# A change to a kernel

A Trainium2 kernel in Tile. Each change is traced through the code before it is run; then its result is given, and at the end why.

## The inputs

From the reference program:

~~~python
kernel_name = 'mk_gnn_resnorm_d2_gnn_r16_06e600'
~~~

The reference program's inputs, by name, type and shape:

~~~text
x: float32 [3125, 128]
src: int32 [100000]
dst: int32 [100000]
L0_gnn_W_self1: float32 [128, 128]
L0_gnn_W_neigh1: float32 [128, 128]
L0_gnn_b1: float32 [128]
L0_gnn_W_self2: float32 [128, 128]
L0_gnn_W_neigh2: float32 [128, 128]
L0_gnn_b2: float32 [128]
L1_gnn_W_pre0: float32 [256, 128]
L1_gnn_b_pre0: float32 [128]
L1_gnn_W_post0: float32 [1664, 128]
L1_gnn_b_post0: float32 [128]
L1_gnn_W_lin0: float32 [128, 128]
L1_gnn_b_lin0: float32 [128]
L1_gnn_ln_w0: float32 [128]
L1_gnn_ln_b0: float32 [128]
L1_gnn_W_pre1: float32 [256, 128]
L1_gnn_b_pre1: float32 [128]
L1_gnn_W_post1: float32 [1664, 128]
L1_gnn_b_post1: float32 [128]
L1_gnn_W_lin1: float32 [128, 128]
L1_gnn_b_lin1: float32 [128]
L1_gnn_ln_w1: float32 [128]
L1_gnn_ln_b1: float32 [128]
~~~

## The kernel

This version passes the check below. Parts that the changes do not touch are left out, as marked.

~~~python
import heapq
from contextlib import ExitStack
import numpy as np
import concourse.bass as bass
import concourse.tile as tile
from concourse import mybir
from concourse._compat import with_exitstack
F32 = mybir.dt.float32
F16 = mybir.dt.float16
BF16 = mybir.dt.bfloat16
F8 = mybir.dt.float8e4
I32 = mybir.dt.int32
I16 = mybir.dt.int16
AF = mybir.ActivationFunctionType
OP = mybir.AluOpType
AX = mybir.AxisListType
PS = bass.MemoryType.PSUM
N = 3125
E = 100000
F = 128
P = 128
NT = 25
TP = 125
LP = N - (NT - 1) * P
GN = 5
NB = 5
RUN = 256
BLK = 800
EL = 64
CAP = 40
CC = CAP + 3
KS = (40, 23, 21, 20, 19, 18, 17, 17, 16, 16, 15, 15, 14, 14, 13, 13, 12, 12, 12, 11, 11, 10, 9, 8, 7)
GC = 10
EU = 32
LOW = -60000.0
ROOT = 11.3138
MAGIC = 12582912.0
def flat(ap, offset, dims):
    return bass.AP(tensor=ap.tensor, offset=ap.offset + offset, ap=dims)
def free(ap):
    n = 1
    for s in ap.shape[1:]:
        n *= s
    return n
class Timeline:
    def __init__(self):
        self.heap, self.n, self.now, self.t, self.loaded, self.last, self.cold = [], 0, 0.0, 0.0, 0.0, None, 3.4
        self.free, self.used, self.parked, self.events = {}, {}, {}, {}
        self.log = []
    def op(self, engine, name, a, k):
        out = k["out"] if "out" in k else a[0]
        if "dma" in name:
            if "indirect" in name:
                cost, delay = 1.05, 3.0
            else:
                cost, delay = 0.46, 1.8 + out.size() * 4 / 360e3
                engine = "dge"
# ... lines 58 to 67 left out
        if engine == "pe":
            cost = 0.01 + n * 0.00042 * (4 if name == "matmul" and src[1].dtype == F32 else 1)
        elif engine == "act":
            cost = 0.06 + max(n, free(src[0])) * 0.00083 + (0.05 if "scale" in k and hasattr(k["scale"], "shape") else 0)
        elif engine == "dve":
            n = max(n, free(src[0])) if src else n
# ... lines 74 to 85 left out
    def engine(self, key, eng):
        class Engine:
            def __getattr__(_, name):
                method = getattr(eng, name)
                def call(*a, **k):
                    r = method(*a, **k)
                    self.op(key, name, a, k)
                    return r
                return call
        return Engine()
    def push(self, at, gen):
        self.n += 1
        heapq.heappush(self.heap, (at, self.n, gen))
    def add(self, gen, at=None):
        self.push(max(self.t, self.loaded) if at is None else at, gen)
    def take(self, key, most):
        if self.used.get(key, 0) >= most or self.parked.get(key):
            yield key
        else:
            self.used[key] = self.used.get(key, 0) + 1
    def give(self, *keys):
        for key in keys:
            if self.parked.get(key):
                self.push(self.t, self.parked[key].pop(0))
            else:
                self.used[key] -= 1
    def set(self, *event, at=None):
        self.events[event] = self.t if at is None else at
        for gen in self.parked.pop(event, []):
            self.push(self.events[event], gen)
    def wait(self, *event):
        if event not in self.events:
            yield event
        elif self.events[event] > self.t:
            yield self.events[event] - self.t
    def run(self, until=None):
        while self.heap and (until is None or until not in self.events):
# ... lines 123 to 131 left out
        assert until is None or until in self.events, (until, self.parked)
        assert until is not None or not any(self.parked.values()), self.parked
@with_exitstack
def tile_gnn(ctx: ExitStack, tc: tile.TileContext, I, out, dbg=None):
# ... lines 136 to 138 left out
    tl = Timeline()
    pe, act, dve, pool_, dma = (tl.engine(k, e) for k, e in (("pe", nc.tensor), ("act", nc.scalar), ("dve", nc.vector),
                                                            ("pool", nc.gpsimd), ("sp", nc.sync)))
    def pool(name, bufs=1, space=None, stack=ctx, side=None):
        kw = {} if space is None else {"space": space}
        if space in (None, PS):
            kw["reuse_waits"] = "tile"
        if side is not None:
            kw["side"] = side
        return stack.enter_context(tc.tile_pool(name=name, bufs=bufs, **kw))
    def tt(o, a, b, op):
        dve.tensor_tensor(o, a, b, op=op)
    def ts(o, a, s1, op0, s2=None, op1=None):
        if op1 is None:
            dve.tensor_scalar(o, a, s1, None, op0=op0)
        else:
            dve.tensor_scalar(o, a, s1, s2, op0=op0, op1=op1)
    def stt(o, a, s, b, op0, op1):
        dve.scalar_tensor_tensor(o, a, s, b, op0=op0, op1=op1)
    def at(ap):
        return bass.IndirectOffsetOnAxis(ap=ap, axis=0)
    def scatter(o, index, v, before):
        pool_.memset(spacer, 0.0)
        st = pool_.indirect_dma_start(out=o, out_offset=at(index), in_=v, in_offset=None)
        for b in before:
            tc.declare_no_dep(st.ins, b.ins, reason="other rows")
        before.append(st)
    def after(reader, scatters):
        for b in scatters:
            tc.add_manual_dep(reader.ins, b.ins.name,
                              mybir.DependencyInfo(mybir.DependencyClass.Sync, mybir.DependencyReason.DATA),
                              reason="rows of every scatter")
    def rows(t):
        return slice(t * TP, (t + 1) * TP)
    def row(ap):
        return ap.rearrange("(o f) -> o f", o=1)
# ... lines 175 to 179 left out
    wk = pool("wkS", 2, stack=sage2_, side="right")
    s1p = pool("s1p", stack=sage1_, side="right")
    oh = pool("oh", 3, stack=sage1_, side="right")
    A = pool("big", stack=bigx).tile([P, NT, N + 3], F8, name="A")
# ... lines 184 to 187 left out
    start = keep.tile([TP, NT], F32, name="start")
    deg = keep.tile([TP, NT], F32, name="deg")
    degc = keep.tile([TP, NT], F32, name="degc")
    rdeg = keep.tile([TP, NT], F32, name="rdeg")
    rdegx = keep.tile([TP, NT], F32, name="rdegx")
    rdegh = keep.tile([TP, NT], F32, name="rdegh")
    offk = keep.tile([TP, NT], F32, name="offk")
    stci = keep.tile([TP, NT], I32, name="stci")
    flg = const.tile([P, 8], F32, name="flg")
    ell = s2p.tile([TP, EL, NT], I16, name="ell")
    elr_ = s2p.tile([TP, EL * NT // 2], I32, name="elr")
    elr = elr_[:, :10 * EL].rearrange("p (b g k) -> p b g k", b=2, g=5)
    hp = s2p.tile([TP, 2, NT, F], F16, name="hp")
    xp = s2p.tile([TP, 2, NT, F], F16, name="xp")
    Bsb = [s2p.tile([P, 13, P], F8, name=f"Bs{i}") for i in range(3)]
    xT = s1p.tile([F, N], F32, name="xT")
    S2 = [s1p.tile([P, TP, 2, 2, 2], BF16, name="S2", bufs=3) for t in range(NB)]
    nD = [dram.tile([2, TP, GN], F32, name=f"nD{t}") for t in range(NB)]
    oD = [dram.tile([TP, F], F32, name=f"oD{t}") for t in range(NT)]
    BD = [dram.tile([P, NT * P], F8, name=f"BD{t}") for t in range(NT)]
    jp = ep.tile([P, P], I32, name="jp", bufs=1)
    th = const.tile([TP, NB], F32, name="th")
    thm = const.tile([TP, NB], F32, name="thm")
    iotaB = const.tile([P, P], BF16, name="iotaB")
    kth = const.tile([TP, GN + 1], F32, name="kth")
    cnt = const.tile([TP, CAP + 1], F32, name="cnt")
    pidx = ep.tile([P, 1], I32, name="pidx", bufs=1)
    kk = const.tile([TP, EL], F32, name="kk")
    ones = const.tile([P, P], F32, name="ones")
    ident = const.tile([P, P], F32, name="ident")
    identB = const.tile([P, P], BF16, name="identB")
    eps = const.tile([P, 1], F32, name="eps")
    spacer = const.tile([1, 1], F32, name="spacer")
    tri = const.tile([P, P], BF16, name="tri")
    onesB = const.tile([TP, TP], BF16, name="onesB")
    lowB = const.tile([TP, TP], BF16, name="lowB")
    onerow = const.tile([P, 1], F32, name="onerow")
    def iota(o, pattern, base=0, step=0):
        pool_.iota(o, pattern=pattern, base=base, channel_multiplier=step, allow_small_or_imprecise_dtypes=True)
# ... lines 227 to 253 left out
    nxt = ep.tile([TP, 1], I32, name="nxt", bufs=1)
    blk = ep.tile([TP, NB], F32, name="blk", bufs=1)
    blki = ep.tile([TP, NB], I32, name="blki", bufs=1)
    gs = ep.tile([TP, NB], F32, name="gs", bufs=1)
    gsi = ep.tile([TP, NB], I32, name="gsi", bufs=1)
    runs = {}
    def everywhere(v, o, op, k=P, name="ps1"):
        diag = ep.tile([TP, TP], F32, name="diag")
        ts(diag, ident[:TP, :TP], v, OP.mult)
        yield from tl.take("pd", 1)
        ps = psM.tile([P, TP], F32, name="pd")
        pe.matmul(ps[:k], ones[:TP, :k], diag, start=True, stop=True)
        op(o, ps[:k])
        tl.give("pd")
    def index():
        dstP = ep.tile([TP, BLK], I32, name="rowt", bufs=1)
# ... lines 270 to 272 left out
        samp = ep.tile([TP, 1], F32, name="samp", bufs=1)
        dve.tensor_copy(samp, dstP[:, 0:1])
        lt = ep.tile([TP, max(BLK, NB * TP)], BF16, name="junk", bufs=1)[:, :NB * TP].rearrange("p (b q) -> p b q", q=TP)
# ... lines 276 to 281 left out
        for t in range(NB):
            c = slice(t, t + 1)
            r = ep.tile([TP, BLK], I32, name="rowt", bufs=1)
            pool_.indirect_dma_start(out=r, out_offset=None, in_=dstrows, in_offset=at(blki[:, c]))
            yield 1.0
            junk = ep.tile([TP, max(BLK, NB * TP)], BF16, name="junk", bufs=1)[:, :BLK]
            sg = ep.tile([TP, 1], F32, name="sg")
# ... lines 289 to 296 left out
            for nm in ("dst", "src"):
                v = ep.tile([TP, RUN], I32, name="run_" + nm)
# ... lines 299 to 303 left out
        dstP = ep.tile([TP, BLK], I32, name="rowt", bufs=1)
# ... lines 305 to 307 left out
        v = ep.tile([TP, max(BLK, NB * TP)], BF16, name="junk", bufs=1)[:, :BLK]
# ... lines 309 to 312 left out
    def keys(t):
        dstR, srcR = runs.pop(t)
        e = [TP, RUN]
        dloc = ep.tile(e, F32, name="dloc")
        ts(dloc, dstR, th[:, t:t + 1], OP.subtract)
        hi = ep.tile(e, F32, name="hi", bufs=1)
        ts(hi, srcR, -62.0, OP.add, 0.008, OP.mult)
        ts(hi, hi, MAGIC, OP.add, -MAGIC, OP.add)
        lo = ep.tile(e, BF16, name="lo")
        stt(lo, hi, -125.0, srcR, OP.mult, OP.add)
        bad = ep.tile(e, F32, name="bad", bufs=1)
# ... lines 324 to 326 left out
        key = ep.tile(e, BF16, name="key")
# ... lines 328 to 331 left out
        pk = psM.tile([P, 4, P], BF16, name="pd")
# ... lines 333 to 340 left out
        sgn = ep.tile([TP, GN + 1], F32, name="sgn")
        junk = ep.tile([TP, RUN], BF16, name="junk2", bufs=1)
# ... lines 343 to 345 left out
        nd = ep.tile([TP, 2, GN], F32, name="nd")
# ... lines 347 to 353 left out
        nr = ep.tile([GN, 2, TP], F32, name="nr")
# ... lines 355 to 357 left out
        pn = psM.tile([TP, 2, GN], F32, name="pd")
# ... lines 359 to 380 left out
        w = wk.tile(d, F32, name="ew1", bufs=1)
        v = wk.tile(d, F32, name="ew2", bufs=1)
# ... lines 383 to 388 left out
    def pow2(bound, name):
        b = const.tile([P, 1], F32, name=name + "_b")
        ts(b, bound, 1e-25, OP.max, 1e25, OP.min)
        u = const.tile([P, 1], I32, name=name + "_u")
        ts(u, b.bitcast(I32), 23, OP.logical_shift_right)
        s = const.tile([P, 1], F32, name=name + "_s")
        v = const.tile([P, 1], I32, name=name + "_v")
        ts(v, u, -1.0, OP.mult, 268.0, OP.add)
        ts(s.bitcast(I32), v, 23, OP.logical_shift_left)
        r = const.tile([P, 1], F32, name=name + "_r")
# ... lines 399 to 401 left out
    def colnorm(w, name, pn):
        sq = wk.tile([P, F], F32, name="sq", bufs=3)
        act.square(sq, w)
        pe.matmul(pn, ones, sq, start=True, stop=True)
        m = const.tile([P, 1], F32, name=name + "_m")
        dve.tensor_reduce(m, pn, axis=AX.X, op=OP.max)
        act.sqrt(m, m)
        return m
    W, brow = {}, {}
    for n in ("L0_gnn_W_self1", "L0_gnn_W_neigh1", "L0_gnn_W_self2", "L0_gnn_W_neigh2"):
        W[n] = s2p.tile([F, F], F32, name=n)
    for n in ("L0_gnn_b1", "L0_gnn_b2"):
        brow[n] = s2p.tile([1, F], F32, name=n)
    sx, sh = [], []
    xv = I["x"].rearrange("(s p) f -> p s f", p=TP)
    def load_x(c):
        x = ep.tile([TP, 5, F], F32, name="x_sb")
        for a, b in ((0, 112), (112, TP)):
            dma.dma_start(x[a:b], xv[a:b, c * 5:(c + 1) * 5])
        return x
    def scales():
        xm = ep.tile([TP, 5], F32, name="xm", bufs=1)
# ... lines 424 to 428 left out
        bb = ep.tile([P, F], F32, name="bb", bufs=1)
# ... lines 430 to 436 left out
        xm1 = ep.tile([TP, 1], F32, name="xm1", bufs=1)
        dve.tensor_reduce(xm1, xm, axis=AX.X, op=OP.max)
        xmax = const.tile([P, 1], F32, name="xmax")
# ... lines 440 to 446 left out
        for k in ("L0_gnn_W_self1", "L0_gnn_W_neigh1"):
            yield from tl.take("pd", 1)
            pn = psM.tile([P, F], F32, name="pd")
# ... lines 450 to 452 left out
        hb = const.tile([P, 1], F32, name="hb")
        tt(hb, nrm[0], nrm[1], OP.add)
        ts(hb, hb, ROOT, OP.mult)
        bm = const.tile([P, 1], F32, name="bm")
# ... lines 457 to 460 left out
    def split_x(c):
# ... lines 462 to 469 left out
        for j0, m in ((0, 4), (4, 1)):
            yield from tl.take("pd", 1)
            px = psM.tile([F, 4, TP], F32, name="pd")
# ... lines 473 to 479 left out
    def build():
        for b in range(NT * NB):
# ... lines 482 to 484 left out
            o = oh.tile([P, 20, P], BF16, name="o")
# ... lines 486 to 494 left out
    def columns(b, o):
        yield from tl.take("pa", 2)
        pa = psA.tile([P, 5, P], F32, name="pa")
# ... lines 498 to 507 left out
    def sage_agg(c, tab, pg, then, name):
        tiles = list(range(c * 4, min(c * 4 + 4, NT)))
        n = len(tiles) * TP
        for s in range(NT):
            for q in range(2):
                pe.matmul(pg[:, :n], tab[:, q, s], A[:TP, s, c * 500:c * 500 + n],
                          start=s == 0 and q == 0, stop=s == NT - 1 and q == 1)
            yield
        g = wk.tile([F, 500], F32, name="aggT")
        act.copy(g[:, :n], pg[:, :n])
        tl.give("pg")
        tl.set(name, c)
        for j, t in enumerate(tiles):
            yield from then(g[:, rows(j)], t)
        tl.give("aggT")
    def sage1():
        for c in range(5):
            yield from tl.wait("xp", c)
        for c in range(7):
            yield from tl.wait("A", min(20 * (c + 1), 125) - 1)
            yield from tl.wait("deg", min(c * 4 + 3, NT - 1) // 5)
            yield from tl.take("aggT", 2)
            yield from tl.take("pg", 1)
            tl.add(sage_agg(c, xp, psM.tile([F, 500], F32, name="pg"), sage1_post, "agg1"))
            yield from tl.wait("agg1", c)
    def sage1_post(g, t):
        yield from tl.take("p1", 1)
        p1 = psM.tile([TP, F], F32, name="p1")
# ... lines 536 to 538 left out
        p2 = psM.tile([TP, F], F32, name="p2")
        pe.matmul(p2, g, W["L0_gnn_W_neigh1"], start=True, stop=True)
        yield
        o2 = wk.tile([P, F], F32, name="z", bufs=3)[:TP]
# ... lines 543 to 546 left out
        h = wk.tile([P, F], F32, name="x1", bufs=3)[:TP]
# ... lines 548 to 551 left out
    def sage1_self2(h, t):
        act.activation(hp[:, 0, t], h, AF.Copy, scale=sh[0][:TP, 0:1])
        yield from tl.take("p2", 1)
        p3 = psM.tile([F, TP], F32, name="p2")
        pe.transpose(p3, h, ident[:TP, :TP])
        yield
        hT = wk.tile([P, F], F32, name="xTt", bufs=3)[:, :TP]
# ... lines 559 to 563 left out
        p4 = psM.tile([TP, F], F32, name="p1")
# ... lines 565 to 568 left out
        o1 = wk.tile([P, F], F32, name="o1", bufs=3)[:TP]
# ... lines 570 to 574 left out
    iD = dram.tile([NT * P, CC], I32, name="iD")
    rank = keep.tile([TP, NT], I32, name="rank")
    six = keep.tile([P, NT, CC], I32, name="six")
    kmax = keep.tile([P, NT], F32, name="kmax")
# ... lines 579 to 594 left out
    def order():
# ... lines 596 to 623 left out
        rc = keep.tile([TP, NT], F32, name="rc")
        dve.tensor_reduce(rc, other.rearrange("p k t -> p t k"), axis=AX.X, op=OP.add)
        yield
        sv0 = keep.tile([TP, 1, NT], I16, name="sv0")
# ... lines 628 to 649 left out
        for o, m in ((tot, onesB), (pre, lowB)):
            for t0 in range(0, NT, 12):
                n = min(12, NT - t0)
                yield from tl.take("pd", 1)
                pr = psd["pd"].tile([TP, 12 * (CAP + 1)], F32, name="pd")
# ... lines 655 to 658 left out
        run = keep.tile([TP, 2, CAP + 1], F32, name="run")
# ... lines 660 to 673 left out
        zi = keep.tile([NT * P - N, CC], I32, name="zi")
# ... lines 675 to 685 left out
    sent = {"i": [], "x": [], "o": []}
    def make_B():
        k = 0
        for t in range(NT):
            yield from tl.wait("A", t * 5 + 4)
            for s0, s1 in ((0, 13), (13, NT)):
                yield from tl.take("B", 1)
                a = wk.tile([P, 13, TP], F8, name="As")
# ... lines 694 to 697 left out
                for s in range(s0, s1, 4):
                    n = min(4, s1 - s)
                    yield from tl.take("pd", 1)
                    pd = psd["pd"].tile([P, 4, TP], F32, name="pd")
# ... lines 702 to 716 left out
    def first():
        for b in range(NB):
            yield from tl.wait("ell", b)
        for t in range(NT):
            yield from tl.wait("hp", t)
        yield from tl.wait("sorted")
        yield from tl.take("B", 1)
        tl.set("first")
# ... lines 725 to 730 left out
    fast = ExitStack()
    wtp = pool("wtp", stack=fast)
    T = wtp.tile([P, 2, NT, 3 * F], F16, name="T")
    WX = [wtp.tile([F, 3 * F], F32, name=f"WX{l}") for l in range(2)]
    WF = wtp.tile([F, 4, 3, F], F32, name="WF")
    bX = [wtp.tile([1, 2 * F], F32, name=f"bX{l}") for l in range(2)]
    lnw = [wtp.tile([P, F], F32, name=f"lnw{l}") for l in range(2)]
    lnb = [wtp.tile([P, F], F32, name=f"lnb{l}") for l in range(2)]
    wpx = ExitStack()
    wpp = pool("wpp", 1, stack=wpx)
    psc = ExitStack()
    psC = pool("psC", 1, PS, stack=psc)
# ... lines 743 to 745 left out
    xD = [dram.tile([N, F], F32, name=f"xD{l}") for l in range(2)]
    gD = [dram.tile([N, 7 * F], F32, name="gD0"), dram.tile([N, 4 * F], F32, name="gD1")]
    wD = [[dram.tile([F, 3 * F], F32, name=f"wxD{l}"), dram.tile([F, 12 * F], F32, name=f"wfD{l}"),
           dram.tile([1, 2 * F], F32, name=f"bxD{l}")] for l in range(2)]
    has = keep.tile([TP, NT], F32, name="has")
    avg = const.tile([P, 1], F32, name="avg")
    ravg = const.tile([P, 1], F32, name="ravg")
    nrm, sT = [], [None, None]
    def lowest():
        low = wpp.tile([1, 2, 2 * F], F16, name="low")
        pool_.memset(low[:, 0], LOW)
        pool_.memset(low[:, 1], 0.0)
        for q in range(2):
            dma.dma_start(T[TP:TP + 1, q, :, F:], low[:, q:q + 1].to_broadcast([1, NT, 2 * F]))
        yield
    def logs():
        ts(has, deg, 0.0, OP.is_gt)
        lg = keep.tile([TP, NT], F32, name="lg")
        lgs = keep.tile([TP, 2], F32, name="lgs")
# ... lines 765 to 767 left out
        psL = psC.tile([P, 2], F32, name="pd")
# ... lines 769 to 776 left out
    def weights():
        for l in range(2):
# ... lines 779 to 782 left out
            wl = wpp.tile([F, F], F32, name="wl")
            dma.dma_start(wl, I[f"L1_gnn_W_lin{l}"])
            bpo = wpp.tile([F, 1], F32, name="bpo")
            dma.dma_start(bpo, I[f"L1_gnn_b_post{l}"].rearrange("(f o) -> f o", o=1))
            bl = wpp.tile([1, F], F32, name="bl")
# ... lines 788 to 792 left out
            pw = psC.tile([F, 4, F], F32, name="pw")
            nrm.append(colnorm(wx[:, 2 * F:], f"n3{l}", pw[:, 0]))
            tl.give("pw")
            tb = const.tile([P, 1], F32, name=f"tb{l}")
            if l == 0:
                ts(tb, nrm[0], ROOT, OP.mult)
            else:
                junk = wk.tile([P, F], F32, name="sq", bufs=3)
                tb2 = const.tile([P, 1], F32, name="tb2")
# ... lines 802 to 809 left out
            for b0 in range(0, 13, 4):
                n = min(4, 13 - b0)
                wp = wpp.tile([F, 4, F], F32, name="wp")
# ... lines 813 to 815 left out
                pw = psC.tile([F, 4, F], F32, name="pw")
# ... lines 817 to 819 left out
                wt = wpp.tile([F, 4, F], F32, name="wt")
# ... lines 821 to 824 left out
                pw = psC.tile([F, 4, F], F32, name="pw")
# ... lines 826 to 828 left out
                for j in range(n):
                    b = b0 + j
                    o = wx[:, F:2 * F] if b == 0 else wf[:, (0, 2, 3, 1)[(b - 1) % 4], (b - 1) // 4]
                    act.copy(o, pw[:, j])
                tl.give("pw")
                yield
                if b0 == 0:
                    yield from tl.take("pw", 1)
                    pw = psC.tile([F, 4, F], F32, name="pw")
# ... lines 838 to 847 left out
    def sage2():
        for c in range(7):
            yield from tl.take("aggT", 2)
            yield from tl.take("pg", 2)
            tl.add(sage_agg(c, hp, psC.tile([F, 500], F32, name="pg", bufs=2), sage2_post, "agg2"))
            yield from tl.wait("agg2", c)
    def layernorm(z, o, w, b, wk, n=P):
        st = wk.tile([P, 6], F32, name="bn", bufs=4)[:n]
        dve.bn_stats(st, z)
        mv = wk.tile([P, 2], F32, name="mv", bufs=4)[:n]
        dve.bn_aggr(mv, st)
        yield
        sd = wk.tile([P, 1], F32, name="sd", bufs=4)[:n]
        act.activation(sd, mv[:, 1:2], AF.Sqrt, bias=eps[:n, 0:1])
        yield
        dve.reciprocal(sd, sd)
        if w is None:
            ts(o, z, mv[:, 0:1], OP.subtract, sd[:, 0:1], OP.mult)
        else:
            stt(o, z, mv[:, 0:1], w, OP.subtract, OP.mult)
            stt(o, o, sd[:, 0:1], b, OP.mult, OP.add)
    def sage2_post(g, t):
        yield from tl.take("z", 3)
        o1 = wk.tile([P, F], F32, name="o1", bufs=3)[:TP]
        dma.dma_start(o1, oD[t])
        yield
        yield from tl.take("p2", 1)
        p2 = psC.tile([TP, F], F32, name="p2")
        pe.matmul(p2, g, W["L0_gnn_W_neigh2"], start=True, stop=True)
        z = wk.tile([P, F], F32, name="z", bufs=3)[:TP]
        stt(z, p2, rdegh[:, t:t + 1], o1, OP.mult, OP.add)
        tl.give("p2")
        tl.add(table0(z, t))
    def table0(z, t):
        x1 = wk.tile([P, F], F32, name="x1", bufs=3)[:TP]
        yield from layernorm(z, x1, None, None, wk, TP)
        if "x1" in dbg:
            dma.dma_start(dbg["x1"][rows(t)], x1)
        dma.dma_start(gD[0][rows(t), 6 * F:], x1)
        yield
        yield from tl.wait("WX", 0)
        yield from tl.take("pT", 1)
        pT = psC.tile([F, TP], F32, name="pT")
        pe.transpose(pT, x1, ident[:TP, :TP])
        yield
        xTt = wk.tile([P, F], F32, name="xTt", bufs=3)[:, :TP]
        act.copy(xTt, pT)
        tl.give("pT")
        yield
        yield from tl.take("pc", 1)
        pc = psC.tile([TP, 3 * F], F32, name="pc")
        pe.matmul(pc, xTt, WX[0], start=True, stop=False)
# ... lines 900 to 902 left out
        xs = wk.tile([P, F], F32, name="xs", bufs=3)[:TP]
        act.activation(xs, xj, AF.Copy, scale=sT[0][0][:TP, 0:1])
        dma.dma_start(xD[0][rows(t)], xs)
        cp = wk.tile([P, 2 * F], F32, name="cp", bufs=3)[:TP]
# ... lines 907 to 913 left out
    def fill(xs, s0, n, wk, bufs):
        t = slice(s0, s0 + n)
        sq = wk.tile([P, n, F], F32, name="sq", bufs=bufs)[:TP]
# ... lines 917 to 927 left out
    def second():
        for t in range(NT):
            yield from tl.wait("T", t)
        yield from tl.wait("weights")
        yield from tl.wait("six")
        yield from tl.wait("BD", NT - 1)
        tl.set("second")
    for g in (lowest(), logs(), weights(), sage2(), second()):
        tl.add(g, tl.now)
    tl.run(("second",))
# ... lines 938 to 940 left out
    gp = pool("gp", 3, stack=fast)
    bp = pool("bp", 2, stack=fast)
    wk = pool("wk", 2, stack=fast)
    psB = pool("psB", 2, PS, stack=fast)
    psS = pool("psS", 1, PS, stack=fast)
    psQ = pool("psQ", 1, PS, stack=fast)
    rD = [dram.tile([P, 2 * F], F32, name=f"rD{i}") for i in range(NT)]
    sD = [dram.tile([P, 3 * F], F32, name=f"sD{i}") for i in range(NT)]
    fint = keep.tile([P, 1], I32, name="fint")
    hasS = keep.tile([P, NT], F32, name="hasS")
    ampS = keep.tile([P, NT], F32, name="ampS")
    attS = keep.tile([P, NT], F32, name="attS")
    def scalars():
        kov = keep.tile([P, NT], F32, name="kov")
        tt(kov, six[:, :, CAP], kmax, OP.is_gt)
        dve.tensor_reduce(flg[:, 4:5], kov, axis=AX.X, op=OP.max)
        fsum = keep.tile([P, 1], F32, name="fsum")
        dve.tensor_reduce(fsum, flg, axis=AX.X, op=OP.add)
        yield from tl.take("pt", 1)
        psF = psQ.tile([P, 1], F32, name="pt")
        pe.matmul(psF, ones, fsum, start=True, stop=True)
        ts(fint, psF, 1.0, OP.min)
        tl.give("pt")
        yield
        dve.tensor_copy(attS, six[:, :, CAP + 2])
        ts(hasS, attS, 0.0, OP.is_gt)
        ts(attS, attS, 1.0, OP.max)
# ... lines 968 to 975 left out
    def layer(l):
        si = sT[l][1]
        f1 = keep.tile([TP, NT], F32, name=f"f1_{l}")
        f2 = keep.tile([TP, NT], F32, name=f"f2_{l}")
        f3 = keep.tile([P, NT], F32, name=f"f3_{l}")
        f3n = keep.tile([P, NT], F32, name=f"f3n_{l}")
        def factors():
            ts(f1, rdeg, si[:TP, 0:1], OP.mult)
            ts(f2, f1, si[:TP, 0:1], OP.mult, 65536.0, OP.mult)
            yield from tl.wait("scalars")
            ts(f3, hasS, si[:, 0:1], OP.mult)
            ts(f3n, f3, -1.0, OP.mult)
            tl.set(l, "factors")
        def rows_B():
            for t in range(NT):
                yield from tl.wait("BD", t)
                yield from tl.take("Bt", 2)
                b = bp.tile([P, NT * P], F8, name="Bt")
                dma.dma_start(b, BD[t])
                st["B", t] = b
                tl.set(l, "Bt", t)
                yield 0
        def tiles():
            for s in range(NT):
                yield from tl.wait(l, "T", s)
            for t in range(NT):
# ... lines 1002 to 1004 left out
                m = wk.tile([P, 4, F], F32, name="m")
                acc = [bp.tile([P, 4, 2 * F], F32, name=f"acc{k}", bufs=1) for k in range(2)]
                for s0 in range(0, NT, 4):
                    n = min(4, NT - s0)
                    yield from tl.take("pb", 2)
                    pb = psB.tile([P, 4, 2 * F], F32, name="pb")
# ... lines 1011 to 1018 left out
                    if s0 == 0:
                        yield from tl.take("ps", 1)
                        ps = psS.tile([P, 2 * F], F32, name="ps")
# ... lines 1022 to 1028 left out
            tl.set(l, "tiles")
        def most(s0, n, pb, accs, m):
            acc = accs[s0 // 4 % 2]
            if s0 < 8:
# ... lines 1033 to 1042 left out
        def moments(t, ps, m):
            e2 = wk.tile([P, 2, F], F32, name="e2")[:TP]
# ... lines 1045 to 1056 left out
        def gathers():
            for i in range(NT):
                k0 = 0
                parts = -(-KS[i] // GC)
                for c in range(parts):
                    n = -(-(KS[i] - k0) // (parts - c))
                    yield from tl.take("g", 3)
                    g = gp.tile([P, GC, F], F32, name="g")
                    for k in range(n):
                        q = pool_.indirect_dma_start(out=g[:, k, :], out_offset=None, in_=xD[l],
                                                     in_offset=at(six[:, i, k0 + k:k0 + k + 1]))
                        if l and i == k0 == k == 0:
                            after(q, sent["x"])
                    k0 += n
                    tl.add(reduce(i, c, parts, g, n))
                    yield -3.0
        def reduce(i, c, parts, g, n):
            if c == 0:
                st["r", i] = wk.tile([P, 2, F], F32, name="r")
            r = st["r", i]
            o = r if c == 0 else wk.tile([P, 2, F], F32, name="r2", bufs=1)
            v = g[:, :n].rearrange("p k f -> p f k")
# ... lines 1079 to 1083 left out
            if c == parts - 1:
                dma.dma_start(rD[i], st.pop(("r", i)).rearrange("p a f -> p (a f)"))
                tl.add(tail(i), tl.stored)
            yield
        def loads():
            for t in range(NT):
                yield from tl.wait(l, "g", t)
            w = 7 * F if l == 0 else 4 * F
            for i in range(NT):
                yield from tl.take("v", 5)
                if i % 5 < 3:
                    v = wk.tile([P, 7 * F], F32, name="v", bufs=3)
                else:
                    v = bp.tile([P, 4, 2 * F], F32, name=f"acc{i % 5 - 3}", bufs=1).rearrange("p a f -> p (a f)")[:, :7 * F]
                pool_.indirect_dma_start(out=v[:, :w], out_offset=None, in_=gD[l],
                                         in_offset=at(six[:, i, CAP + 1:CAP + 2]))
                if l:
                    dma.dma_start(v[:, w:], sD[i])
                st["v", i] = v
                tl.set(l, "v", i, at=tl.loaded)
                yield -3.0
        def tail(i):
            yield from tl.wait(l, "v", i)
            yield from tl.wait(l, "factors")
            yield from tl.take("tail", 4)
            v = st.pop(("v", i))
            u = wk.tile([P, 2, F], F32, name="u", bufs=4)
            dma.dma_start(u.rearrange("p a f -> p (a f)"), rD[i])
# ... lines 1112 to 1117 left out
            tt(v[:, :F], v[:, :F], c, OP.add)
            if l == 0 and "st" in dbg:
                dma.dma_start(dbg["st"][i][:, :2 * F], v[:, :2 * F])
                dma.dma_start(dbg["st"][i][:, 2 * F:], u_)
                dma.dma_start(dbg["six"][i], six[:, i])
            yield
            yield from tl.take("pt", 1)
            pt = psQ.tile([F, 4, P], F32, name="pt")
            for j, a in enumerate((v[:, :F], v[:, F:2 * F], u[:, 0], u[:, 1])):
                pe.transpose(pt[:, j], a, ident)
            yield
            yield from tl.take("mt", 2)
            mt = wk.tile([F, 4, P], F32, name="mt")
            act.copy(mt, pt)
            tl.give("pt")
            yield
            yield from tl.wait("WF", l)
            yield from tl.take("pq", 2)
            pq = psQ.tile([P, 3, F], F32, name="pq", bufs=2)
            for j in range(4):
                pe.matmul(pq.rearrange("p a f -> p (a f)"), mt[:, j], WF[:, j].rearrange("k a f -> k (a f)"),
                          start=j == 0, stop=j == 3)
                yield
            tl.give("mt")
            y = wk.tile([P, F], F32, name="y", bufs=4)
            stt(y, pq[:, 1], ampS[:, i:i + 1], base, OP.mult, OP.add)
            stt(y, pq[:, 2], attS[:, i:i + 1], y, OP.mult, OP.add)
            tt(y, pq[:, 0], y, OP.add)
            tl.give("pq")
            if i == NT - 1:
                tl.set(l, "projected")
            h = wk.tile([P, F], F32, name="h", bufs=4)
            yield from layernorm(y, h, lnw[l], lnb[l], wk)
            n = P if i < NT - 1 else LP
            if l:
                tt(y, h, res, OP.add)
                yield
                z = wk.tile([P, F], F32, name="z", bufs=4)
                yield from layernorm(y, z, None, None, wk)
                scatter(out, six[:n, i, CAP + 1:CAP + 2], z[:n], sent["o"])
                tl.give("tail", "v")
                return
            stt(h, h, 0.0, res, OP.max, OP.add)
# ... lines 1161 to 1163 left out
            yield from tl.take("pt", 1)
            pT = psQ.tile([F, P], F32, name="pt")
            pe.transpose(pT, h, ident)
            yield
            hT = wk.tile([F, P], F32, name="hT", bufs=4)
            act.copy(hT, pT)
            tl.give("pt")
            tt(res, res, h, OP.add)
            yield
            yield from tl.take("pq", 2)
            pc = psQ.tile([P, 3 * F], F32, name="pq", bufs=2)
            pe.matmul(pc, hT, WX[1], start=True, stop=False)
            pe.matmul(pc[:, :2 * F], ones[:1, :], bX[1], start=False, stop=True)
            yield
            act.activation(y, pc[:, 2 * F:], AF.Copy, scale=sT[1][0][:, 0:1])
            scatter(xD[1], six[:n, i, CAP + 1:CAP + 2], y[:n], sent["x"])
            tl.set("x", i, at=tl.stored)
            act.activation(c, pc[:, :F], AF.Copy, scale=hasS[:, i:i + 1])
            act.copy(base, pc[:, F:2 * F])
            tl.give("pq")
            dma.dma_start(sD[i], v[:, 4 * F:])
            tl.give("tail", "v")
        st = {}
        for g in (factors(), rows_B(), tiles(), gathers(), loads()):
            tl.add(g)
    def next_table():
# ... lines 1190 to 1195 left out
        yield from tl.wait(0, "tiles")
        tl.add(second_layer())
        for c in range(5):
            yield from tl.take("g", 3)
            g = gp.tile([P, GC, F], F32, name="g")
            xs = g[:TP, :5]
            q = dma.dma_start(xs, xv1[:, c * 5:(c + 1) * 5])
            if c == 0:
                after(q, sent["x"])
            yield
            sq = g[:TP, 5:10]
# ... lines 1207 to 1219 left out
    def second_layer():
        layer(1)
        yield
# ... lines 1223 to 1235 left out
        general(tc, I, out, dict(ones=ones, ident=ident, eps=eps, wD=wD))
def general(tc, I, out, C):
    nc = tc.nc
    def tt(o, a, b, op):
        nc.vector.tensor_tensor(o, a, b, op=op)
    def ts(o, a, s1, op0, s2=None, op1=None):
        if op1 is None:
            nc.vector.tensor_scalar(o, a, s1, None, op0=op0)
        else:
            nc.vector.tensor_scalar(o, a, s1, s2, op0=op0, op1=op1)
    def stt(o, a, s, b, op0, op1):
        nc.vector.scalar_tensor_tensor(o, a, s, b, op0=op0, op1=op1)
    ones, ident = C["ones"], C["ident"]
    with ExitStack() as ctx:
        gb = ctx.enter_context(tc.tile_pool(name="gb", bufs=1))
        gw = ctx.enter_context(tc.tile_pool(name="gw", bufs=2))
        gd = ctx.enter_context(tc.tile_pool(name="gd", bufs=1, space=bass.MemoryType.DRAM))
        gq = ctx.enter_context(tc.tile_pool(name="gq", bufs=1, space=bass.MemoryType.PSUM))
        tab = gb.tile([F, N, 4], F32, name="tab")
        acc = gb.tile([F, N, 4], F32, name="acc")
        xT = [gb.tile([F, N], F32, name=f"gxT{i}") for i in range(2)]
        W = {}
        for n in ("W_self1", "W_neigh1", "W_self2", "W_neigh2"):
            W[n] = gb.tile([F, F], F32, name="g" + n)
            nc.sync.dma_start(W[n], I["L0_gnn_" + n])
        for n in ("b1", "b2"):
            W[n] = gb.tile([1, F], F32, name="g" + n)
            nc.sync.dma_start(W[n], I["L0_gnn_" + n].rearrange("(o f) -> o f", o=1))
        hD = [gd.tile([N, F], F32, name=f"ghD{i}") for i in range(2)]
        dD = gd.tile([1, N], F32, name="gdD")
        WX, WF, bX, lnw, lnb = [], [], [], [], []
        for l in range(2):
            for lst, d, shape in ((WX, C["wD"][l][0], [F, 3 * F]), (WF, C["wD"][l][1], [F, 4, 3, F]),
                                  (bX, C["wD"][l][2], [1, 2 * F])):
                lst.append(gb.tile(shape, F32, name=f"gw{len(shape)}{shape[0]}{l}"))
                v = lst[-1]
                nc.sync.dma_start(v.rearrange("k a b f -> k (a b f)") if len(shape) == 4 else v, d)
            for lst, n in ((lnw, "w"), (lnb, "b")):
                lst.append(gb.tile([TP, F], F32, name=f"gln{n}{l}"))
                nc.sync.dma_start(lst[-1], flat(I[f"L1_gnn_ln_{n}{l}"], 0, [[0, TP], [1, F]]))
        rows = lambda t: slice(t * TP, (t + 1) * TP)
        def edges():
            nc.vector.memset(acc[:, :, :2], 0.0)
            nc.vector.memset(acc[:, :, 2:], -3.0e38)
            with tc.For_i(0, E, EU) as e0:
                ed = gw.tile([1, 2, EU], I32, name="ed")
                for j, n in enumerate(("src", "dst")):
                    nc.sync.dma_start(ed[:, j], I[n].rearrange("(o e) -> o e", o=1)[:, bass.ds(e0, EU)])
                for k in range(EU):
                    a, d = (nc.vector.value_load(ed[0:1, j, k:k + 1], min_val=0, max_val=N - 1) for j in range(2))
                    for op, c in ((OP.add, slice(0, 2)), (OP.max, slice(2, 4))):
                        tt(acc[:, bass.ds(d, 1), c], acc[:, bass.ds(d, 1), c], tab[:, bass.ds(a, 1), c], op)
        def transposed(xt, o, t):
            p = gq.tile([F, TP], F32, name="gp1")
            nc.tensor.transpose(p, xt, ident[:TP, :TP])
            nc.scalar.copy(o[:, rows(t)], p)
        def fill(second):
            if second:
                nc.scalar.square(tab[:, :, 1], tab[:, :, 0])
            else:
                nc.vector.memset(tab[:, :, 1:2], 1.0)
            nc.vector.tensor_copy(tab[:, :, 2], tab[:, :, 0])
            ts(tab[:, :, 3], tab[:, :, 0], -1.0, OP.mult)
        for t in range(NT):
            xt = gw.tile([TP, F], F32, name="gx")
# ... lines 1301 to 1306 left out
        dr = gb.tile([NT, TP], F32, name="gdr")
        nc.sync.dma_start(dr, dD.rearrange("o (t p) -> (o t) p", p=TP))
        pd = gq.tile([TP, NT], F32, name="gp1")
        nc.tensor.transpose(pd, dr, ident[:NT, :NT])
        small = lambda n: gb.tile([TP, NT], F32, name="g" + n)
# ... lines 1312 to 1316 left out
        lgs = gb.tile([TP, 1], F32, name="glgs")
        nc.scalar.activation(lg, deg, AF.Ln, bias=1.0, accum_out=lgs)
        pl = gq.tile([P, 1], F32, name="gp1")
        nc.tensor.matmul(pl, ones[:TP, :], lgs, start=True, stop=True)
        avg = gb.tile([P, 1], F32, name="gavg")
        nc.scalar.mul(avg, pl, 1.0 / N)
        ravg = gb.tile([P, 1], F32, name="gravg")
# ... lines 1324 to 1328 left out
        def project(wf, ms, w0, base, y, t):
            pt = gq.tile([F, 2, TP], F32, name="gp2")
            for j in range(2):
                nc.tensor.transpose(pt[:, j], ms[:, j], ident[:TP, :TP])
            mt = gw.tile([F, 2, TP], F32, name="gmt")
            nc.scalar.copy(mt, pt)
            pq = gq.tile([TP, 3, F], F32, name="gp3")
# ... lines 1336 to 1341 left out
        def layernorm(z, o):
            st = gw.tile([TP, 6], F32, name="gbn")
            nc.vector.bn_stats(st, z)
            mv = gw.tile([TP, 2], F32, name="gmv")
            nc.vector.bn_aggr(mv, st)
            sd = gw.tile([TP, 1], F32, name="gsd")
            nc.scalar.activation(sd, mv[:, 1:2], AF.Sqrt, bias=C["eps"][:TP, 0:1])
            nc.vector.reciprocal(sd, sd)
            ts(o, z, mv[:, 0:1], OP.subtract, sd[:, 0:1], OP.mult)
        def sage(t, xin, wself, wneigh, b):
            p1 = gq.tile([TP, F], F32, name="gp1")
            nc.tensor.matmul(p1, xin[:, rows(t)], W[wself], start=True, stop=False)
            nc.tensor.matmul(p1, ones[:1, :TP], W[b], start=False, stop=True)
            p2 = gq.tile([TP, F], F32, name="gp2")
            nc.tensor.matmul(p2, acc[:, rows(t), 0], W[wneigh], start=True, stop=True)
            o = gw.tile([TP, F], F32, name="go")
            nc.scalar.activation(o, p2, AF.Copy, scale=rdeg[:, t:t + 1])
            tt(o, p1, o, OP.add)
            return o
# ... lines 1361 to 1367 left out
        for t in range(NT):
            h = sage(t, xT[1], "W_self2", "W_neigh2", "b2")
            xt = gw.tile([TP, F], F32, name="gx")
            nc.sync.dma_start(xt, I["x"][rows(t)])
            tt(h, h, xt, OP.add)
            x1 = gw.tile([TP, F], F32, name="gx1")
# ... lines 1374 to 1376 left out
        for l in range(2):
            xin = xT[l]
            for t in range(NT):
                pj = gq.tile([F, TP], F32, name="gp1")
# ... lines 1381 to 1384 left out
            for t in range(NT):
                p4 = gq.tile([TP, 4, F], F32, name="gp4")
                for j in range(4):
                    nc.tensor.transpose(p4[:, j], acc[:, rows(t), j], ident)
                pc = gq.tile([TP, 2 * F], F32, name="gp2")
                nc.tensor.matmul(pc, xin[:, rows(t)], WX[l][:, :2 * F], start=True, stop=False)
                nc.tensor.matmul(pc, ones[:1, :TP], bX[l], start=False, stop=True)
                ch = gw.tile([TP, 2, F], F32, name="gch")
                nc.scalar.activation(ch[:, 0], pc[:, :F], AF.Copy, scale=has[:, t:t + 1])
                nc.scalar.copy(ch[:, 1], pc[:, F:])
                ms = gw.tile([TP, 2, F], F32, name="gms")
                e2 = gw.tile([TP, 2, F], F32, name="ge2")
# ... lines 1397 to 1403 left out
                y = gw.tile([TP, F], F32, name="gy")
                project(WF[l], ms, 0, ch[:, 1], y, t)
                mm = gw.tile([TP, 2, F], F32, name="gmm")
# ... lines 1407 to 1410 left out
                h = gw.tile([TP, F], F32, name="gh")
# ... lines 1412 to 1414 left out
                prev = gw.tile([TP, F], F32, name="gprev")
# ... lines 1416 to 1420 left out
                else:
                    tt(h, h, prev, OP.add)
                    x1 = gw.tile([TP, F], F32, name="gx1")
                    nc.sync.dma_start(x1, hD[0][rows(t)])
                    tt(h, h, x1, OP.add)
                    z = gw.tile([TP, F], F32, name="gz")
                    layernorm(h, z)
                    nc.sync.dma_start(out[rows(t)], z)
def kernel(**inputs):
# ... lines 1430 to 1433 left out
    for name, a in inputs.items():
        a = np.ascontiguousarray(a)
        arrays[f"in_{name}"] = a
        aps[name] = nc.dram_tensor(f"in_{name}", a.shape, mybir.dt.from_np(a.dtype), kind="ExternalInput").ap()
    out = nc.dram_tensor("out_0", (N, F), F32, kind="ExternalOutput").ap()
# ... lines 1439 to 1443 left out
~~~

## The check

Each version is built for the chip and then run in the instruction-level simulator with its race detector on. The run must end, and the outputs must be finite and agree with the reference within bounds. A version can fail by a data race, a semaphore race, a deadlock, NaN or inf, wrong values, a read of memory that it has not written, or a refusal by the build. The simulator fills memory that was never written with NaN and refuses most reads of bytes that still belong to an earlier tile. Tile gives a tile its slot at its first write; tiles of one tag take their slots in the order in which the code first writes them, while other ready work may be reordered; a deadlock over slots is found when the kernel is built.

## Change 1, to the kernel above

~~~diff
--- before.py
+++ after.py
@@ -31,6 +31,8 @@
 CC = CAP + 3
 KS = (40, 23, 21, 20, 19, 18, 17, 17, 16, 16, 15, 15, 14, 14, 13, 13, 12, 12, 12, 11, 11, 10, 9, 8, 7)
 GC = 10
+NV = 10
+NTAIL = 7
 EU = 32
 LOW = -60000.0
 ROOT = 11.3138
@@ -751,10 +753,10 @@
     avg = const.tile([P, 1], F32, name="avg")
     ravg = const.tile([P, 1], F32, name="ravg")
     nrm, sT = [], [None, None]
+    low = wtp.tile([1, 2, 2 * F], F16, name="low")
+    pool_.memset(low[:, 0], LOW)
+    pool_.memset(low[:, 1], 0.0)
     def lowest():
-        low = wpp.tile([1, 2, 2 * F], F16, name="low")
-        pool_.memset(low[:, 0], LOW)
-        pool_.memset(low[:, 1], 0.0)
         for q in range(2):
             dma.dma_start(T[TP:TP + 1, q, :, F:], low[:, q:q + 1].to_broadcast([1, NT, 2 * F]))
         yield
@@ -852,12 +854,12 @@
             tl.add(sage_agg(c, hp, psC.tile([F, 500], F32, name="pg", bufs=2), sage2_post, "agg2"))
             yield from tl.wait("agg2", c)
     def layernorm(z, o, w, b, wk, n=P):
-        st = wk.tile([P, 6], F32, name="bn", bufs=4)[:n]
+        st = wk.tile([P, 6], F32, name="bn", bufs=NTAIL + 1)[:n]
         dve.bn_stats(st, z)
-        mv = wk.tile([P, 2], F32, name="mv", bufs=4)[:n]
+        mv = wk.tile([P, 2], F32, name="mv", bufs=NTAIL + 1)[:n]
         dve.bn_aggr(mv, st)
         yield
-        sd = wk.tile([P, 1], F32, name="sd", bufs=4)[:n]
+        sd = wk.tile([P, 1], F32, name="sd", bufs=NTAIL + 1)[:n]
         act.activation(sd, mv[:, 1:2], AF.Sqrt, bias=eps[:n, 0:1])
         yield
         dve.reciprocal(sd, sd)
@@ -956,11 +958,11 @@
         dve.tensor_reduce(flg[:, 4:5], kov, axis=AX.X, op=OP.max)
         fsum = keep.tile([P, 1], F32, name="fsum")
         dve.tensor_reduce(fsum, flg, axis=AX.X, op=OP.add)
-        yield from tl.take("pt", 1)
-        psF = psQ.tile([P, 1], F32, name="pt")
+        yield from tl.take("pq", 3)
+        psF = psQ.tile([P, 3, F], F32, name="pq", bufs=3)[:, 0, :1]
         pe.matmul(psF, ones, fsum, start=True, stop=True)
         ts(fint, psF, 1.0, OP.min)
-        tl.give("pt")
+        tl.give("pq")
         yield
         dve.tensor_copy(attS, six[:, :, CAP + 2])
         ts(hasS, attS, 0.0, OP.is_gt)
@@ -1088,13 +1090,11 @@
         def loads():
             for t in range(NT):
                 yield from tl.wait(l, "g", t)
+            Tv = T.bitcast(F32).rearrange("p q t f -> p (q t f)")[:, :NV * 7 * F].rearrange("p (n f) -> p n f", n=NV)
             w = 7 * F if l == 0 else 4 * F
             for i in range(NT):
-                yield from tl.take("v", 5)
-                if i % 5 < 3:
-                    v = wk.tile([P, 7 * F], F32, name="v", bufs=3)
-                else:
-                    v = bp.tile([P, 4, 2 * F], F32, name=f"acc{i % 5 - 3}", bufs=1).rearrange("p a f -> p (a f)")[:, :7 * F]
+                yield from tl.take("v", NV)
+                v = Tv[:, i % NV]
                 pool_.indirect_dma_start(out=v[:, :w], out_offset=None, in_=gD[l],
                                          in_offset=at(six[:, i, CAP + 1:CAP + 2]))
                 if l:
@@ -1105,9 +1105,9 @@
         def tail(i):
             yield from tl.wait(l, "v", i)
             yield from tl.wait(l, "factors")
-            yield from tl.take("tail", 4)
+            yield from tl.take("tail", NTAIL)
             v = st.pop(("v", i))
-            u = wk.tile([P, 2, F], F32, name="u", bufs=4)
+            u = wk.tile([P, 2, F], F32, name="u", bufs=NTAIL)
             dma.dma_start(u.rearrange("p a f -> p (a f)"), rD[i])
             yield
             c, base, res = (v[:, k * F:(k + 1) * F] for k in (4, 5, 6))
@@ -1121,57 +1121,56 @@
                 dma.dma_start(dbg["st"][i][:, 2 * F:], u_)
                 dma.dma_start(dbg["six"][i], six[:, i])
             yield
-            yield from tl.take("pt", 1)
-            pt = psQ.tile([F, 4, P], F32, name="pt")
+            yield from tl.take("pb", 2)
+            pt = psB.tile([P, 4, 2 * F], F32, name="pb")[:, :2].rearrange("p a (b f) -> p (a b) f", b=2)
             for j, a in enumerate((v[:, :F], v[:, F:2 * F], u[:, 0], u[:, 1])):
                 pe.transpose(pt[:, j], a, ident)
             yield
             yield from tl.take("mt", 2)
             mt = wk.tile([F, 4, P], F32, name="mt")
             act.copy(mt, pt)
-            tl.give("pt")
+            tl.give("pb")
             yield
             yield from tl.wait("WF", l)
-            yield from tl.take("pq", 2)
-            pq = psQ.tile([P, 3, F], F32, name="pq", bufs=2)
+            yield from tl.take("pq", 3)
+            pq = psQ.tile([P, 3, F], F32, name="pq", bufs=3)
             for j in range(4):
                 pe.matmul(pq.rearrange("p a f -> p (a f)"), mt[:, j], WF[:, j].rearrange("k a f -> k (a f)"),
                           start=j == 0, stop=j == 3)
                 yield
             tl.give("mt")
-            y = wk.tile([P, F], F32, name="y", bufs=4)
+            y = wk.tile([P, F], F32, name="y", bufs=NTAIL)
             stt(y, pq[:, 1], ampS[:, i:i + 1], base, OP.mult, OP.add)
             stt(y, pq[:, 2], attS[:, i:i + 1], y, OP.mult, OP.add)
             tt(y, pq[:, 0], y, OP.add)
             tl.give("pq")
             if i == NT - 1:
                 tl.set(l, "projected")
-            h = wk.tile([P, F], F32, name="h", bufs=4)
+            h = wk.tile([P, F], F32, name="h", bufs=NTAIL)
             yield from layernorm(y, h, lnw[l], lnb[l], wk)
             n = P if i < NT - 1 else LP
             if l:
                 tt(y, h, res, OP.add)
                 yield
-                z = wk.tile([P, F], F32, name="z", bufs=4)
-                yield from layernorm(y, z, None, None, wk)
-                scatter(out, six[:n, i, CAP + 1:CAP + 2], z[:n], sent["o"])
+                yield from layernorm(y, h, None, None, wk)
+                scatter(out, six[:n, i, CAP + 1:CAP + 2], h[:n], sent["o"])
                 tl.give("tail", "v")
                 return
             stt(h, h, 0.0, res, OP.max, OP.add)
             if "h1" in dbg:
                 dma.dma_start(dbg["h1"][i], h)
             yield
-            yield from tl.take("pt", 1)
-            pT = psQ.tile([F, P], F32, name="pt")
+            yield from tl.take("pb", 2)
+            pT = psB.tile([P, 4, 2 * F], F32, name="pb")[:, 0, :P]
             pe.transpose(pT, h, ident)
             yield
-            hT = wk.tile([F, P], F32, name="hT", bufs=4)
+            hT = wk.tile([F, P], F32, name="hT", bufs=3)
             act.copy(hT, pT)
-            tl.give("pt")
+            tl.give("pb")
             tt(res, res, h, OP.add)
             yield
-            yield from tl.take("pq", 2)
-            pc = psQ.tile([P, 3 * F], F32, name="pq", bufs=2)
+            yield from tl.take("pq", 3)
+            pc = psQ.tile([P, 3 * F], F32, name="pq", bufs=3)
             pe.matmul(pc, hT, WX[1], start=True, stop=False)
             pe.matmul(pc[:, :2 * F], ones[:1, :], bX[1], start=False, stop=True)
             yield
@@ -1195,6 +1194,7 @@
             yield from tl.wait("x", i)
         yield from tl.wait(0, "tiles")
         tl.add(second_layer())
+        tl.add(lowest())
         for c in range(5):
             yield from tl.take("g", 3)
             g = gp.tile([P, GC, F], F32, name="g")
~~~

### Trace

1. The hunks in order.
   - Constants: NV = 10, NTAIL = 7.
   - `low` moves from pool wpp to wtp. Its memsets are traced once; `lowest()` keeps the two DMAs into T's row 125.
   - `layernorm`: bn, mv and sd go from 4 to 8 slots.
   - `scalars`: psF moves from tag pt to tag pq, now 3 slots.
   - `loads`: v becomes slot `i % NV` of an F32 view of T. The v tag and the borrowed acc tiles go.
   - `tail`: the cap goes from 4 to 7; u, y and h get 7 slots, z goes, hT gets 3. The transposes move to psB's pb; pq has 3 slots.
   - `next_table` adds a second `lowest()`.

2. Size of the view. T is [128, 2, 25, 384] F16, so 19200 elements, 38400 bytes a partition, or 9600 F32. The view takes 10 × 7 × 128 = 8960 F32, 35840 bytes. Slot 9 ends at 8960, inside T. T is dense and 384 is even, so the bitcast gives 192 F32 per row and (q t f) merges. Each slot starts at a multiple of 3584 bytes, aligned for F32.

3. PSUM. psB: 128-partition tiles of 4 × 256 × 4 = 4096 bytes, two banks, × 2 = 4. psS: 1024 bytes, 1 bank. psQ: pq is 1536 bytes, one bank, × 3 = 3. The total is 8 of 8. A pt tag still in use would need a ninth. The printed users were psF, pt and pT, and all three are renamed. The diff touches no other, but `next_table` and `scalars` are partly left out, so an unseen user cannot be read.

4. PSUM views. `[:, :2].rearrange("p a (b f) -> p (a b) f", b=2)` gives [128, 4, 128], 2048 bytes, exactly the tile's first bank. Each transpose writes 512 bytes there, and `act.copy(mt, pt)` reads after them. `[:, 0, :P]` is 512 bytes of bank 0. psF `[:, 0, :1]` is [128, 1]. The pc matmul writes 384 columns, within one bank. In pq the group opens with `start=j == 0` and is alone in its bank, so the accumulation rule of the Trainium skill's PSUM page (the first matmul clears the bank's bits) is kept.

5. SBUF. In the fast phase v's three slots free 10752 bytes and z frees 2048, hT 512. Added: u 3072, y 1536, h 1536, low 1024, and small statistics of at most a few hundred bytes. The net falls by over 5 KiB. In the table phase low only changes pool, and wkS grows by the small statistics. The total cannot be formed from the printed lines; the growth is small.

6. Does the first v load destroy T while layer 0 still reads it? `loads` first waits on `(l, "g", t)` for all 25 t. Who sets that is in left-out lines. It guards gD, whose rows hold the finished moments of tile t, and those follow tile t's matmuls on T. If so, the T reads are traced before slot 0 is written, and the dependency tracking orders the DMA behind them.

7. Does `next_table` refill T while a tail still uses v there? Its last x wait comes before anything is added. In `tail`, `tl.set("x", i, at=tl.stored)` is followed, with no yield, by writes to c and base, `dma.dma_start(sD[i], v[:, 4 * F:])` and the give. Thus every layer-0 use of a slot is traced before a waiter resumes. The refill becomes a later write on the same tile.

8. Row 125 is clobbered: v covers 128 partitions, so LOW and 0.0 in `T[TP:TP+1, q, :, F:]` are lost in layer 0. The added `tl.add(lowest())` writes them again for layer 1. Is it traced before layer 1's first T matmul? `tiles` waits for `(1, "T", s)` at every s, and `next_table` only reaches those sets through five chunks, each with a DMA and a yield. `lowest()` is pushed before the first chunk at max(t, loaded). It therefore comes first, as far as the printed yields show. Its source `low` now lives in wtp on `fast`, so it outlives wpp, which held it before. Its two memsets precede both runs.

9. Rows 126 and 127, and row 125's columns 0 to 127, now hold gather bits. `lowest` never wrote them, and no printed line does. A matmul on them would have been a read of memory that it has not written in the version that passes, unless one of the left-out lines fills them.

10. Fixed slots and `take("v", NV)`: the counter limits live tiles to ten but does not name which one finished. Load 10 goes to slot 0 when any tail gives. Could tail 1 give before tail 0? Then tail 0's later reads of v would see row block 10: wrong values with no race. Loads set `"v", i` in order of i, at rising `tl.loaded`. The parked lists for tail, pb, mt and pq are first in, first out: `take` yields to the queue when anyone is parked, and `give` pops index 0. All tails of a layer run the same steps over in-order engines, and ties in the heap go by `self.n`. Tail 0 therefore gives first, then 1; load 10 meets tail 0, load 11 tail 1, and load 24 (slot 4) tail 14. The body of `run` that turns a yield into a time is left out, so this holds only if those times rise together.

11. Slot cycles. hT has 3 slots under 7 tails. A fourth hT copy needs the first tail's pc matmul, which needs a pq. Could that pq be held by a tail whose pt sits behind the fourth tail's pb? The first tail parks on pq one yield after its own copy, before the fourth copies, and the queue is first in, first out, so its pc is written before that later pq. mt is held across the pq wait, and pq holders never ask for mt or pb. bn, mv and sd: at most 7 tails hold one each, and there are 8.
   Tiles also use pb, but tails start only after v loads, which follow all of the layer's moments, so the two do not contend. WF of layer 1 waits on "projected", set by layer 0's last tail without needing any layer-1 tail.

12. h reused for the final norm: `tt(y, h, res, OP.add)` consumes h, then `layernorm(y, h, None, None, wk)` writes it from y, and the scatter reads h[:n]. z is needed nowhere else here. The slot's next writer waits for the scatter through tracking. The Trainium skill's DMA page says only a completion semaphore orders dependent DMAs; sD reads v and load i + 10 overwrites it, and both are accesses to tile T, so a wait is generated.

13. Weighing: no fault follows from the printed lines. The riskiest access is the load into `Tv[:, i % NV]`; it is closed by the first-in-first-out `give` and the identical tail steps for slot order, and by the wait on all g for T's readers. Remaining doubt lies in the hidden `run` times, where an overtaking would give wrong values, and in a possible unseen pt user. The forecast is that the version passes.

Verdict before the run: it passes the check (chance of passing: 77 in 100).

### Result

The version passed the check.

## Why change 1 passed

A near version deadlocked:

~~~text
DeadlockException: Deadlock detected!
Tile mv_17155 (needed by I-17156, InstBNStatsAggregate from kernel.py::93) is waiting for a slot of tag 'mv' (without tag= or offset=, a tile's tag is its name) of pool 'wk' (bufs=4); all of that tag's slots are held by mv_17121, mv_17130, mv_17140, mv_17151.
If the tiles on a line above must be live at the same time, raise bufs= for their tag or give some of them another tag.
  line 1439, in kernel: with tile.TileContext(nc) as tc:
~~~

From that version to this one:

~~~diff
--- before.py
+++ after.py
@@ -855,10 +855,10 @@
             yield from tl.wait("agg2", c)
     def layernorm(z, o, w, b, wk, n=P):
-        st = wk.tile([P, 6], F32, name="bn", bufs=4)[:n]
+        st = wk.tile([P, 6], F32, name="bn", bufs=NTAIL + 1)[:n]
         dve.bn_stats(st, z)
-        mv = wk.tile([P, 2], F32, name="mv", bufs=4)[:n]
+        mv = wk.tile([P, 2], F32, name="mv", bufs=NTAIL + 1)[:n]
         dve.bn_aggr(mv, st)
         yield
-        sd = wk.tile([P, 1], F32, name="sd", bufs=4)[:n]
+        sd = wk.tile([P, 1], F32, name="sd", bufs=NTAIL + 1)[:n]
         act.activation(sd, mv[:, 1:2], AF.Sqrt, bias=eps[:n, 0:1])
         yield
~~~

The tightest place is the statistics tags in `layernorm`. From `dve.bn_aggr(mv, st)` each `mv` stays live across two `yield`s, until `ts` or the first `stt` reads it; the second `stt` reads only `sd`. In those gaps other tails run, and `yield from tl.take("tail", NTAIL)` now admits 7 at once. With four slots, a fifth tail can trace its `bn_aggr` before the first tail's last read of `mv`. Both stand on the Vector engine. The fifth then waits for a slot that only reads traced after it would free, and with this kernel's `tc.manual_schedule()` the build keeps the written order on the Vector engine, so in the near version those reads stayed behind it and none was freed.

The near run's message shows this: `mv_17155`, needed by `I-17156, InstBNStatsAggregate`, waits while mv_17121, mv_17130, mv_17140 and mv_17151 hold all of `bufs=4`. Which tails own them, and in which layer, is not printed; that the four were all between aggregate and last read is likely.

The line that keeps it right is `bufs=NTAIL + 1`, 8 slots against 7 tails. A tail holds one `mv` at a time: in layer 1 the second `layernorm` starts after the first's last read is traced. The rule, that a tag's live tiles must fit its slots, comes from the message. Before the change, the cap of 4 tails matched `bufs=4`.

On a chip. No chip run of this version is shown, and a pass in the simulator leaves that open.

The trace in hindsight. The forecast was right. Step 11 covers the place: "at most 7 tails hold one each, and there are 8". It gives the count but not why four would fail, and step 13 calls the T view the riskiest access instead.
Step 8 overstates the loss in row 125: the view covers 8960 of T's 9600 F32 a partition, so the last 1280 F16 of q = 1 keep their values, and the refill is needed for the rest.
Step 8's "It therefore comes first" is not proven: `lowest()` is pushed at `max(self.t, self.loaded)`, while `next_table` goes straight on to its first chunk, and the effect of a bare `yield` is left out.
Step 11's "WF of layer 1 waits on "projected"" rests on a left-out waiter; only the set is printed. Step 6 rests on the unseen setter of `g`, step 10 on the hidden times in `run`.
The pass settles, for the checker, that the PSUM tags fit, slot order holds and the refill of row 125 serves layer 1. The other recounted numbers stand.

To carry over. When a cap on coroutines in flight is raised, recount every tag whose tile stays live across a yield, those inside shared helpers such as `layernorm` included, against the new cap.
